# A change to a kernel

A Trainium2 kernel in Tile for eight cores. Each change is traced through the code before it is run; then its result is given, and at the end why.

## The inputs

From the reference program:

~~~python
kernel_name = 'mk_prb_d1_jaxref_r4_0e6463'
~~~

The reference program's inputs, by name, type and shape, before any split over the cores:

~~~text
L0_attn_x: bfloat16 [4, 2048, 256]
L0_attn_Wq: bfloat16 [256, 256]
L0_attn_Wk: bfloat16 [256, 256]
L0_attn_Wv: bfloat16 [256, 256]
L0_attn_Wo: bfloat16 [256, 256]
L0_ffn_w_gate: bfloat16 [704, 256]
L0_ffn_w_up: bfloat16 [704, 256]
L0_ffn_w_down: bfloat16 [256, 704]
~~~

## The kernel

This version passes the check below.

~~~python
import numpy as np
from concourse import mybir
import concourse.bass as bass
F32 = mybir.dt.float32
BF16 = mybir.dt.bfloat16
F16 = mybir.dt.float16
ACT = mybir.ActivationFunctionType
ALU = mybir.AluOpType
AX = mybir.AxisListType
GROUPS = [list(range(8))]
def input_shard_spec():
    ab = ("core_a", "core_b")
    abh = ("core_a", "core_b", "hbm")
    return {
        "L0_attn_x": (ab, None, None),
        "L0_ffn_w_gate": (abh, None),
        "L0_ffn_w_up": (abh, None),
        "L0_ffn_w_down": ("hbm", ab),
    }
def _tables():
    inv = 1.0 / 10000.0 ** (np.arange(8, dtype=np.float64) / 8)
    cos = np.zeros((2, 128, 2048), np.float16)
    sin = np.zeros((2, 128, 2048), np.float16)
    smask = np.zeros((2, 64, 128), np.float32)
    for h in range(2):
        pos = np.zeros(2048)
        for kb in range(16):
            i = np.arange(64)
            pos[kb * 128 : kb * 128 + 64] = 128 * kb + 2 * i + h
            pos[kb * 128 + 64 : kb * 128 + 128] = 128 * kb + 2 * i + 1 - h
        ang = pos[None, :] * inv[:, None]
        for d in range(16):
            sg = -1.0 if d < 8 else 1.0
            for hd in range(8):
                cos[h, hd * 16 + d] = np.cos(ang[d % 8])
                sin[h, hd * 16 + d] = sg * np.sin(ang[d % 8])
        kp = pos[:128]
        qp = pos[:64]
        ok = kp[:, None] <= qp[None, :]
        smask[h] = np.where(ok.T, 0.0, -65000.0)
    return cos, sin, smask
def _banks(qa, qb):
    kbs = [(kb, max(64 * kb, qa), qb) for kb in range(qb // 64)]
    if qa == 0:
        kbs = kbs[1:] + kbs[:1]
    total = sum(q1 - q0 for _, q0, q1 in kbs) // 64
    n = -(-total // 8)
    widths = [64 * (total * (i + 1) // n - total * i // n) for i in range(n)]
    widths.sort()
    out = []
    todo = list(kbs)
    for w in widths:
        row, c = [], 0
        while c < w:
            kb, q0, q1 = todo.pop(0)
            q2 = min(q1, q0 + w - c)
            row.append((kb, c, q0, q2))
            c += q2 - q0
            if q2 < q1:
                todo.insert(0, (kb, q2, q1))
        for r in range(4):
            out.append((w, [(r, *x) for x in row]))
    return out
def _units(banks, sizes):
    units = []
    i = 0
    while i < len(banks):
        n = next(sizes)
        units.append((n, banks[i : i + n]))
        i += n
    return units
def kernel(tc, ins, outs):
    nc = tc.nc
    x = ins["L0_attn_x"]
    out = outs[0]
    V, S, G, T = nc.vector, nc.scalar, nc.gpsimd, nc.tensor
    U16, U32, I32 = mybir.dt.uint16, mybir.dt.uint32, mybir.dt.int32
    cos_np, sin_np, sm_np = _tables()
    import itertools
    import ml_dtypes
    d_cs = nc.inline_tensor(np.stack([cos_np, sin_np], axis=2), "c_cs")
    sm4 = np.concatenate([sm_np.reshape(2, 2, 32, 128).transpose(0, 2, 1, 3)] * 4, axis=1)
    smx = np.concatenate([sm4.reshape(2, 128, 256), np.concatenate([sm_np, sm_np], axis=1)], axis=2)
    d_sm = nc.inline_tensor(smx.astype(np.float16), "c_sm")
    d_idh = nc.inline_tensor(np.eye(128, dtype=np.float16), "c_idh")
    d_idb = nc.inline_tensor(np.eye(128).astype(ml_dtypes.bfloat16), "c_idb")
    blk = np.zeros((128, 8), np.float32)
    for i in range(128):
        blk[i, i // 16] = 2.86**2 / 256.0
    d_blk = nc.inline_tensor(blk, "c_blk")
    pid = nc.sync.partition_id()
    par = nc.sync.snap(pid % 2)
    from contextlib import ExitStack
    with ExitStack() as es:
        pool = lambda name, bufs=1, **k: es.enter_context(tc.sbuf_pool(name=name, bufs=bufs, **k))
        per = pool("per")
        ps_a = es.enter_context(tc.psum_pool(name="ps_a", bufs=1))
        ps_b = es.enter_context(tc.psum_pool(name="ps_b", bufs=1))
        ps_pv = es.enter_context(tc.psum_pool(name="ps_pv", bufs=1))
        ps_m = es.enter_context(tc.psum_pool(name="ps_m", bufs=2))
        tmp = pool("tmp", 2)
        ppool = pool("ppool", 2)
        fpool = pool("fpool", 2)
        load = [0.0]
        def mm(o, w, r, tile_position=None, **k):
            load[0] += r.free_size() * w.partition_size() * min(1.0, max(w.free_size(), 32) / 128) / 128
            if tile_position is not None:
                k["tile_position"] = tile_position
            T.matmul(o, w, r, **k)
        def tr(o, i, d):
            load[0] += i.partition_size() * i.partition_size() / 128
            T.transpose(o, i, d)
        wz = per.tile([128, 512], BF16, name="wz")
        V.memset(wz[:].bitcast(U32), 0)
        one64 = per.tile([128, 64], BF16, name="one64")
        V.memset(one64[:], 1.0)
        def warm(n, ps):
            for _ in range(n):
                mm(ps, wz[:, 0:128], wz[:, 0 : ps.free_size()], start=True, stop=True)
        xs = per.tile([128, 2, 8, 256], BF16, name="xs")
        xv = x[0, :, :].rearrange("(t p two) c -> two p t c", p=128, two=2)
        cs = per.tile([128, 2, 2048], F16, name="cs", tag="cs_wall")
        cosT, sinT = cs[:, 0, :], cs[:, 1, :]
        idh = per.tile([128, 128], F16, name="idh")
        idb = per.tile([128, 128], BF16, name="idb")
        smt = per.tile([128, 3, 128], F16, name="smt")
        sm16 = smt[:, 2, :]
        blkm = per.tile([128, 8], F32, name="blkm")
        wload = {}
        def load_x(t0, n):
            nc.sync.dma_start(out=xs[:, 0, t0 : t0 + n, :], in_=xv[bass.ds(par, 1), :, t0 : t0 + n, :].squeeze(0))
            nc.sync.dma_start(out=xs[:, 1, t0 : t0 + n, :], in_=xv[bass.ds(1 - par, 1), :, t0 : t0 + n, :].squeeze(0))
        def load_w(n, eng):
            w = per.tile([128, 2, 256], BF16, name="w" + n)
            eng.dma_start(out=w[:], in_=ins["L0_attn_W" + n][:, :].rearrange("(m p) c -> p m c", p=128))
            wload[n] = w
        load_x(0, 2)
        nc.scalar.dma_start(out=idb[:], in_=d_idb[:, :])
        load_w("k", nc.scalar)
        load_x(2, 2)
        load_w("q", nc.scalar)
        nc.scalar.dma_start(out=idh[:], in_=d_idh[:, :])
        load_w("v", nc.scalar)
        nc.sync.dma_start(out=cs[:, :, 0:1024], in_=d_cs[bass.ds(par, 1), :, :, 0:1024].squeeze(0))
        nc.sync.dma_start(out=blkm[:], in_=d_blk[:, :])
        nc.sync.dma_start(out=smt[:].rearrange("p a k -> p (a k)"), in_=d_sm[bass.ds(par, 1), :, :].squeeze(0))
        wsh = per.tile([128, 688], BF16, name="wsh")
        G.memset(wsh[:].bitcast(U32), 0)
        def late_loads():
            load_x(4, 4)
            nc.sync.dma_start(out=wsh[0:88, 0:256], in_=ins["L0_ffn_w_gate"][:, :])
            nc.sync.dma_start(out=wsh[0:88, 256:512], in_=ins["L0_ffn_w_up"][:, :])
            nc.sync.dma_start(out=wsh[:, 512:688], in_=ins["L0_ffn_w_down"][:, :])
            nc.sync.dma_start(out=cs[:, :, 1024:2048], in_=d_cs[bass.ds(par, 1), :, :, 1024:2048].squeeze(0))
            load_w("o", nc.sync)
        Kaug = [per.tile([128, 2048], F16, name=f"Kaug{g}") for g in range(4)]
        Qz = [per.tile([128, 1024], F16, name=f"Qz{g}") for g in range(4)]
        Vt = per.tile([128, 16, 16, 32], BF16, name="Vt")
        ONES16 = 0x3C003C00
        for g in range(2):
            G.memset(Kaug[g][:].bitcast(U32), ONES16)
            G.memset(Qz[g][:].bitcast(U32), 0)
        vt32 = Vt[:].rearrange("p b h d -> p (b h d)").bitcast(U32).rearrange("p (x d) -> p x d", d=16)
        G.memset(vt32[:, 0:128, 8:16], 0x3F803F80)
        for g in range(2, 4):
            G.memset(Kaug[g][:].bitcast(U32), ONES16)
            G.memset(Qz[g][:].bitcast(U32), 0)
        G.memset(vt32[:, 128:256, 8:16], 0x3F803F80)
        wT = {}
        def wtr(n, pp=None):
            pst = (pp or ps_m).tile([128, 2, 256], BF16, name="pst", tag="m" if pp is None else "pv")
            for kc in range(2):
                for m in range(2):
                    tr(pst[:, kc, m * 128 : m * 128 + 128], wload[n][:, m, kc * 128 : kc * 128 + 128], idb[:])
            wt = per.tile([128, 2, 256], BF16, name="wT" + n)
            S.copy(wt[:], pst[:])
            wT[n] = wt[:]
            if n in ("k", "q"):
                wr = per.tile([128, 2, 16, 2, 8], BF16, name="wR" + n)
                pv = pst[:].rearrange("p k (h two d) -> p k h two d", two=2, d=8)
                for a in range(2):
                    S.copy(
                        wr[:, :, :, a, :].rearrange("p k h d -> p (k h) d"),
                        pv[:, :, :, 1 - a, :].rearrange("p k h d -> p (k h) d"),
                    )
                wT[n + "r"] = wr[:].rearrange("p k h two d -> p k (h two d)")
        st = per.tile([128, 2, 8, 6], F32, name="st")
        rstd = per.tile([128, 2, 8], F32, name="rstd")
        nmr = per.tile([128, 2, 8], F32, name="nmr")
        xno = per.tile([128, 8, 256], F16, name="xno")
        xnT = per.tile([128, 2, 2048], F16, name="xnT", tag="xnT_acc")
        def ln_stats(t):
            for o in range(2):
                V.bn_stats(st[:, o, t, :], xs[:, o, t, :])
        def ln_comb(t0, n, fill=()):
            sl = slice(t0, t0 + n)
            f = lambda i: st[:, :, sl, i]
            sm_ = tmp.tile([128, 2, n], F32, name="ln_sm", tag=f"ln_sm{n}")
            dm = tmp.tile([128, 2, n], F32, name="ln_dm", tag=f"ln_dm{n}")
            sv = tmp.tile([128, 2, n], F32, name="ln_sv", tag=f"ln_sv{n}")
            fill = list(fill)
            def gap():
                if fill:
                    fill.pop(0)()
            V.tensor_tensor(dm[:], f(1), f(4), ALU.subtract)
            V.tensor_tensor(sv[:], f(2), f(5), ALU.add)
            V.tensor_tensor(sm_[:], f(1), f(4), ALU.add)
            V.scalar_tensor_tensor(dm[:], dm[:], 0.25, dm[:], ALU.mult, ALU.mult)
            V.tensor_scalar(sv[:], sv[:], 1.0 / 256.0, 1e-5, ALU.mult, ALU.add)
            gap()
            V.tensor_tensor(sv[:], sv[:], dm[:], ALU.add)
            gap()
            r = rstd[:, :, sl]
            V.tensor_scalar(r.bitcast(I32), sv[:].bitcast(I32), -0.5, float(0x5F3759DF), ALU.mult, ALU.add)
            gap()
            for _ in range(2):
                V.tensor_tensor(dm[:], r, r, ALU.mult)
                gap()
                V.scalar_tensor_tensor(dm[:], dm[:], -0.5, sv[:], ALU.mult, ALU.mult)
                gap()
                V.scalar_tensor_tensor(r, dm[:], 1.5, r, ALU.add, ALU.mult)
            V.scalar_tensor_tensor(nmr[:, :, sl], sm_[:], -0.5, r, ALU.mult, ALU.mult)
            for f_ in fill:
                f_()
        def xn_tr(t, eng, act, pp=None):
            ps = (pp or ps_m).tile([128, 2, 2, 2, 64], F16, name="psx", tag="m" if pp is None else "pv")
            for o in range(2):
                if o == 0:
                    xn = xno[:, t, :]
                else:
                    xn = tmp.tile([128, 256], F16, name="xn", bufs=4)[:]
                V.tensor_scalar(xn, xs[:, o, t, :], rstd[:, o, t : t + 1], nmr[:, o, t : t + 1], ALU.mult, ALU.add)
                for kc in range(2):
                    tr(ps[:, kc, :, o, :], xn[:, kc * 128 : kc * 128 + 128], idh[:])
            dst = xnT[:, :, t * 256 : t * 256 + 256]
            src = ps[:].rearrange("p k a o i -> p k (a o i)")
            if act:
                S.copy(dst, src)
            else:
                V.tensor_copy(dst, src)
        KQd = per.tile([128, 2, 3072], F16, name="KQd", tag="KQd_every")
        Kd = [KQd[:, m, 0:2048] for m in range(2)]
        Qd = [KQd[:, m, 2048:3072] for m in range(2)]
        own = lambda ap: ap.rearrange("p (b o i) -> p b o i", o=2, i=64)[:, :, 0, :]
        aqs = {}
        def proj(n, m, c, act, banks=None):
            t1 = tmp.tile([128, 512], F16, name="rp1")
            t2 = tmp.tile([128, 512], F16, name="rp2")
            if n == "k":
                cc, sn = cosT[:, 512 * c : 512 * c + 512], sinT[:, 512 * c : 512 * c + 512]
                dst = Kd[m][:, 512 * c : 512 * c + 512]
                r = lambda ap: ap
            else:
                cc, sn = own(cosT[:, 1024 * c : 1024 * c + 1024]), own(sinT[:, 1024 * c : 1024 * c + 1024])
                dst = Qd[m][:, 512 * c : 512 * c + 512]
                r = lambda ap: ap.rearrange("p (b i) -> p b i", i=64)
            def half(v):
                w = (wT[n], wT[n + "r"])[v]
                ps = ps_m.tile([128, 512], F32, name="psq", tag="m") if banks is None else banks[v]
                for kc in range(2):
                    if n == "k":
                        rhs = xnT[:, kc, 512 * c : 512 * c + 512]
                    else:
                        rhs = own(xnT[:, kc, 1024 * c : 1024 * c + 1024])
                    mm(ps[:], w[:, kc, 128 * m : 128 * m + 128], rhs, start=kc == 0, stop=kc == 1)
                tt = (t1, t2)[v]
                if v == 1 and act:
                    tb = tmp.tile([128, 512], F16, name="rp3")
                    S.copy(tb[:], ps[:])
                    V.tensor_tensor(r(tt[:]), r(tb[:]), sn, ALU.mult)
                else:
                    V.tensor_tensor(r(tt[:]), r(ps[:]), (cc, sn)[v], ALU.mult)
            half(0)
            yield
            half(1)
            V.tensor_tensor(dst, t1[:], t2[:], ALU.add)
            if n == "q":
                aq = tmp.tile([128, 512], BF16, name="aq")
                if act:
                    S.activation(aq[:], dst, ACT.Square)
                else:
                    V.tensor_tensor(aq[:], dst, dst, ALU.mult)
                aqs[m, c] = aq
            cl = slice(512 * c, 512 * c + 512)
            for gg in range(2):
                g = 2 * m + gg
                eng = nc.gpsimd if gg and act else nc.sync
                for r_ in range(4):
                    src = (Kd if n == "k" else Qd)[m][64 * gg + 16 * r_ : 64 * gg + 16 * r_ + 16, cl]
                    eng.dma_start(out=(Kaug if n == "k" else Qz)[g][32 * r_ : 32 * r_ + 16, cl], in_=src)
        def set_c(src, m, c0, c1):
            for gg in range(2):
                nc.sync.dma_start(out=Qz[2 * m + gg][16::32, c0:c1], in_=src[4 * gg : 4 * gg + 4, :])
        wc = [None, None]
        kas = {}
        def ksum(m, act):
            ka = tmp.tile([128, 1], F32, name="ka")
            jk = tmp.tile([128, 256], F32, name="jk", bufs=1)
            k0 = Kd[m][:, 0:256]
            if act:
                S.activation(jk[:], k0, ACT.Square, accum_out=ka[:])
            else:
                V.scalar_tensor_tensor(jk[:], k0, 1.0, k0, ALU.mult, ALU.mult, accum_out=ka[:])
            kas[m] = ka
        def cvec(m, c):
            if c == 0:
                w = per.tile([128, 8], BF16, name=f"wc{m}")
                V.tensor_scalar(w[:], blkm[:, 0:8], kas[m][:], None, ALU.mult)
                wc[m] = w
            aq = aqs[m, c]
            ps = ps_m.tile([128, 4, 8], F32, name="psc", tag="m")
            for qt in range(4):
                mm(ps[:, qt, :], aq[:, 128 * qt : 128 * qt + 128], wc[m][:], start=True, stop=True)
            rt = tmp.tile([128, 4, 8], I32, name="rt")
            V.tensor_scalar(rt[:], ps[:].bitcast(I32), 0.5, float(127 << 22), ALU.mult, ALU.add)
            c16 = tmp.tile([128, 4, 8], F16, name="c16")
            V.tensor_scalar(c16[:], rt[:].bitcast(F32), -1.0, None, ALU.mult)
            yield
            ps2 = ps_m.tile([8, 512], F16, name="psc2", tag="m")
            for qt in range(4):
                tr(ps2[:, 128 * qt : 128 * qt + 128], c16[:, qt, :], idh[:])
            cr = tmp.tile([8, 512], F16, name="cr")
            V.tensor_copy(cr[:], ps2[:])
            q0 = 64 if c == 0 else 0
            set_c(cr[:, q0:512], m, 512 * c + q0, 512 * c + 512)
        def first_max(m):
            cf = tmp.tile([64, 8], F16, name="cf")
            for gg in range(2):
                g = 2 * m + gg
                sc = tmp.tile([64, 4, 128], F32, name="sc")
                for r in range(4):
                    ps = ps_m.tile([64, 128], F32, name="psf", tag="m")
                    rows = slice(32 * r, 32 * r + 16)
                    mm(ps[:], Qz[g][rows, 0:64], Kaug[g][rows, 0:128], start=True, stop=True)
                    V.tensor_tensor(sc[:, r, :], ps[:], sm16[0:64, :], ALU.add)
                    if r == 1:
                        yield
                V.tensor_reduce(cf[:, 4 * gg : 4 * gg + 4], sc[:], AX.X, ALU.max, negate=True)
                yield
            ps = ps_m.tile([8, 64], F16, name="psft", tag="m")
            tr(ps[:], cf[:], idh[0:64, 0:64])
            cft = tmp.tile([8, 64], F16, name="cft")
            V.tensor_copy(cft[:], ps[:])
            set_c(cft, m, 0, 64)
        def vproj(k2, act, pp=None):
            ps = (pp or ps_m).tile([128, 2, 256], F32, name="psv", tag="m" if pp is None else "pv")
            for a in range(2):
                kb = 2 * k2 + a
                for kc in range(2):
                    mm(
                        ps[:, a, :], xnT[:, kc, kb * 128 : kb * 128 + 128], wT["v"][:, kc, :], start=kc == 0, stop=kc == 1
                    )
            dst = Vt[:, 2 * k2 : 2 * k2 + 2, :, 0:16].rearrange("p b h d -> p (b h) d")
            src = ps[:].rearrange("p b (h d) -> p (b h) d", d=16)
            if act:
                S.copy(dst, src)
            else:
                V.tensor_copy(dst, src)
        O = per.tile([128, 8, 256], BF16, name="O")
        lall = per.tile([128, 4, 8, 4], F32, name="lall")
        def attn_units(tiles):
            sizes = itertools.cycle((3, 2))
            out = []
            for qa, qb in tiles:
                if qb == 64:
                    row = [(256, [(r, 0, 64 * g, 0, 64) for g in range(4)]) for r in range(4)]
                    us = _units(row, sizes)
                    for k, (size, u) in enumerate(us):
                        out.append((qa, qb, -1, size, u, k == 0, k == len(us) - 1))
                    continue
                for g in range(4):
                    us = _units(_banks(qa, qb), sizes)
                    for k, (size, u) in enumerate(us):
                        out.append((qa, qb, g, size, u, k == 0, k == len(us) - 1))
            return out
        def qk(unit):
            qa, qb, g, size, u, _, _ = unit
            n = len(u)
            ps = (ps_a if size == 3 else ps_b).tile([128, size, 512], F32, name="pss", tag="s")
            for level in itertools.zip_longest(*[[(i, *x_) for x_ in segs] for i, (_, segs) in enumerate(u)]):
                level = [x_ for x_ in level if x_]
                for i, r, kb, c0, q0, q1 in level:
                    g_ = g if g >= 0 else c0 // 64
                    mm(
                        ps[:, i, c0 : c0 + q1 - q0],
                        Kaug[g_][32 * r : 32 * r + 32, kb * 128 : kb * 128 + 128],
                        Qz[g_][32 * r : 32 * r + 32, q0:q1],
                        start=True,
                        stop=True,
                    )
                for hh in range(2):
                    for i, r, kb, c0, q0, q1 in level:
                        if q0 == 64 * kb:
                            rows = slice(32 * r, 32 * r + 32)
                            mm(
                                ps[:, i, c0 + 32 * hh : c0 + 32 * hh + 32],
                                smt[rows, hh, :],
                                idh[rows, rows],
                                start=False,
                                stop=True,
                                skip_group_check=True,
                            )
            P = ppool.tile([128, size, 512], BF16, name="P", tag=f"P{size}")
            i = 0
            while i < n:
                k = i
                while k < n and u[k][0] == u[i][0]:
                    k += 1
                S.activation(P[:, i:k, 0 : u[i][0]], ps[:, i:k, 0 : u[i][0]], ACT.Exp, scale=0.25)
                i = k
            return P
        cur = {}
        def pv_mm(unit, P):
            qa, qb, g, size, u, first, last = unit
            if first:
                cur["pv"] = ps_pv.tile([128, 512], F32, name="pv", tag="pv")
                cur["seen"] = [0] * 4
                cur["open"] = True
                cur["cover"] = [set() for _ in range(4)]
                cur["n"] = sum(1 for _, b in _banks(qa, qb) for x_ in b if x_[0] == 0) if g >= 0 else 4
            off = qa // 128 * 128
            pv, seen, nseg = cur["pv"], cur["seen"], cur["n"]
            for level in itertools.zip_longest(*[[(i, *x_) for x_ in segs] for i, (_, segs) in enumerate(u)]):
                for i, r, kb, c0, q0, q1 in [x_ for x_ in level if x_]:
                    seen[r] += 1
                    p0, g_ = (q0 - off, g) if g >= 0 else (c0, c0 // 64)
                    cur["cover"][r].update(range(p0 // 64, (p0 + q1 - q0) // 64))
                    mm(
                        pv[32 * r : 32 * r + 32, p0 : p0 + q1 - q0],
                        Vt[:, kb, 4 * g_ + r, :],
                        P[:, i, c0 : c0 + q1 - q0],
                        start=seen[r] == 1,
                        stop=seen[r] == nseg,
                        tile_position=(0, 32 * r),
                        skip_group_check=True,
                    )
            if last:
                cur["open"] = False
                n = qb - off if g >= 0 else 256
                if qa > off:
                    mm(pv[:, 0:64], idb[:], one64[:], start=False, stop=True, skip_group_check=True)
                U = tmp.tile([128, 512], BF16, name="U")
                V.tensor_copy(U[:, 0:n], pv[:, 0:n])
                return U
        def epilogue(unit, U):
            qa, qb, g = unit[0:3]
            nq = -(-(qb - qa) // 128)
            ut = ps_m.tile([128, 4, 4, 32], BF16, name="ut", tag="m")
            if g < 0:
                for k in range(4):
                    tr(ut[0:64, k, :, :].rearrange("p r d -> p (r d)"), U[:, 64 * k : 64 * k + 64], idb[:])
                rl = tmp.tile([128, 4, 4], F32, name="rl")
                V.tensor_copy(lall[0:64, :, 0, :], ut[0:64, :, :, 16])
                V.reciprocal(rl[0:64], lall[0:64, :, 0, :])
                V.tensor_tensor(
                    O[0:64, 0, :].rearrange("p (g r d) -> p g r d", r=4, d=16),
                    ut[0:64, :, :, 0:16],
                    rl[0:64].unsqueeze(3).broadcast_to([64, 4, 4, 16]),
                    ALU.mult,
                )
                return
            for qt in range(nq):
                tr(ut[:, qt, :, :].rearrange("p r d -> p (r d)"), U[:, qt * 128 : qt * 128 + 128], idb[:])
            qs = slice(qa // 128, qb // 128)
            V.tensor_copy(lall[:, g, qs, :], ut[:, 0:nq, :, 16])
            rl = tmp.tile([128, 4, 4], F32, name="rl")
            V.reciprocal(rl[:, 0:nq, :], lall[:, g, qs, :])
            V.tensor_tensor(
                O[:, qs, 64 * g : 64 * g + 64].rearrange("p q (r d) -> p q r d", d=16),
                ut[:, 0:nq, :, 0:16],
                rl[:, 0:nq, :].unsqueeze(3).broadcast_to([128, nq, 4, 16]),
                ALU.mult,
            )
        b3 = lambda ap: ap.rearrange("p (n k) -> p n k", k=16)
        def scales(src, n, floor, name):
            ab = fpool.tile([128, n], F32, name=name + "ab", tag="qab" + name)
            s = fpool.tile([128, n], F32, name=name + "s", tag="qs" + name)
            iv = fpool.tile([128, n], F32, name=name + "iv", tag="qiv" + name)
            V.tensor_reduce(ab[:], b3(src), AX.X, ALU.max, apply_absolute_value=True)
            V.tensor_scalar(s[:], ab[:], 1.0 / 6.0, floor, ALU.mult, ALU.max)
            V.reciprocal(iv[:], s[:])
            return s, iv
        def quant(dst, src, n, floor, post, name):
            bc = lambda ap: ap.unsqueeze(2).broadcast_to([128, n, 16])
            s, iv = scales(src, n, floor, name)
            t = fpool.tile([128, n * 16], BF16, name=name + "t", tag="qt", bufs=3)
            m = fpool.tile([128, n * 16], BF16, name=name + "m", tag="qm", bufs=2)
            G.tensor_tensor(b3(t[:]), b3(src), bc(iv[:]), ALU.mult)
            yield
            V.tensor_scalar(m[:].bitcast(U16), t[:].bitcast(U16), 0x7FFF, None, ALU.bitwise_and)
            V.tensor_scalar(m[:], m[:], 1.0, 68.0, ALU.max, ALU.mult)
            V.tensor_tensor(t[:], t[:], m[:], ALU.add)
            V.tensor_tensor(t[:], t[:], m[:], ALU.subtract)
            if post != 1.0:
                s2 = fpool.tile([128, n], F32, name=name + "s2", tag="qs2" + name)
                V.tensor_scalar(s2[:], s[:], post, None, ALU.mult)
                s = s2
            G.tensor_tensor(b3(dst), b3(t[:]), bc(s[:]), ALU.mult)
        wq = per.tile([128, 688], BF16, name="wq")
        wl = []
        def wgather():
            wall = per.tile([128, 8, 688], BF16, name="wall", tag="cs_wall")
            wl.append(wall)
            yield from quant(wq[:], wsh[:], 43, 1e-12, 1.0, "w")
            with tc.collective(replica_groups=GROUPS, shared_outs=[wall[:]], sems=1) as cc:
                (recv,) = cc.sems
                inc = cc.remote_dma_broadcast_einops(wall[:], wq[:], remote_sem=recv, repeat="R p f -> S p R f")
                cc.wait_inc(recv, inc, acquire=[wall[:]])
        wguT = per.tile([128, 2, 2, 704], BF16, name="wguT")
        wdn = per.tile([128, 2, 704], BF16, name="wdn")
        wdT = per.tile([128, 6, 256], BF16, name="wdT")
        def wtrans_gu(kc, z):
            wall = wl[0]
            ps = ps_m.tile([128, 704], BF16, name="psw", tag="m")
            for R in range(8):
                tr(
                    ps[:, 88 * R : 88 * R + 88],
                    wall[0:88, R, 256 * z + 128 * kc : 256 * z + 128 * kc + 128],
                    idb[0:88, 0:88],
                )
            V.tensor_copy(wguT[:, kc, z, :], ps[:])
        def wdn_load():
            wall = wl[0]
            for hb in range(2):
                nc.sync.dma_start(
                    out=wdn[:, hb, :].rearrange("p (a c) -> p a c", a=4),
                    in_=wall[:].rearrange("p (a h) c -> p h a c", h=2)[:, hb, :, 512:688],
                )
        def wtrans_d(c):
            ps = ps_m.tile([128, 3, 256], BF16, name="psd", tag="m")
            for k in range(3):
                n = 64 if c + k == 5 else 128
                for hb in range(2):
                    tr(
                        ps[0:n, k, 128 * hb : 128 * hb + 128],
                        wdn[:, hb, 128 * (c + k) : 128 * (c + k) + n],
                        idb[:],
                    )
            if c == 0:
                V.tensor_copy(wdT[:, 0:3, :], ps[:])
            else:
                V.tensor_copy(wdT[:, 3:5, :], ps[:, 0:2, :])
                V.tensor_copy(wdT[0:64, 5, :], ps[0:64, 2, :])
        al = []
        xq = per.tile([128, 8, 256], BF16, name="xq")
        def xquant(t2):
            sl = slice(2 * t2, 2 * t2 + 2)
            f = lambda t: t[:, sl, :].rearrange("p t c -> p (t c)")
            return quant(f(xq), f(xno), 32, 1e-12, 1.0, "x")
        xqT = {}
        def ffn_x(t):
            ps = ps_m.tile([128, 2, 2, 128], BF16, name="psxq", tag="m")
            for a in range(2):
                for kc in range(2):
                    tr(ps[:, a, kc, :], xq[:, t + a, kc * 128 : kc * 128 + 128], idb[:])
            xt = fpool.tile([128, 2, 2, 128], BF16, name="xqT")
            V.tensor_copy(xt[:], ps[:])
            xqT[t], xqT[t + 1] = xt[:, 0], xt[:, 1]
        hqs = {}
        def ffn_gu(t):
            hh = fpool.tile([128, 704], F32, name="hh")
            for c0, c1 in ((0, 256), (256, 512), (512, 704)):
                n = c1 - c0
                pg = ps_m.tile([128, 2, 256], F32, name="pg", tag="m")
                for z in range(2):
                    for kc in range(2):
                        mm(
                            pg[:, z, 0:n], xqT[t][:, kc, :], wguT[:, kc, z, c0:c1], start=kc == 0, stop=kc == 1,
                        )
                th = fpool.tile([128, 256], F32, name="th")
                S.activation(th[:, 0:n], pg[:, 0, 0:n], ACT.Tanh, scale=0.5)
                V.scalar_tensor_tensor(hh[:, c0:c1], th[:, 0:n], 1.0, pg[:, 0, 0:n], ALU.add, ALU.mult)
                V.tensor_tensor(hh[:, c0:c1], hh[:, c0:c1], pg[:, 1, 0:n], ALU.mult)
                yield
            hqs[t] = fpool.tile([128, 704], BF16, name="hq")
            yield from quant(hqs[t][:], hh[:], 44, 2e-12, 0.5, "h")
        def ffn_d(t):
            hq = hqs[t]
            ph = ps_m.tile([128, 6, 128], BF16, name="ph", tag="m")
            for c in range(6):
                n = 64 if c == 5 else 128
                tr(ph[0:n, c, :], hq[:, 128 * c : 128 * c + n], idb[:])
            hqT = fpool.tile([128, 6, 128], BF16, name="hqT")
            V.tensor_copy(hqT[:, 0:5, :], ph[:, 0:5, :])
            V.tensor_copy(hqT[0:64, 5, :], ph[0:64, 5, :])
            yield
            pd = ps_m.tile([128, 256], F32, name="pd", tag="m")
            for c in range(6):
                n = 64 if c == 5 else 128
                mm(pd[:], hqT[0:n, c, :], wdT[0:n, c, :], start=c == 0, stop=c == 5)
            if not al:
                al.append(per.tile([128, 8, 256], F32, name="acc", tag="xnT_acc"))
            V.tensor_tensor(al[0][:, t, :], pd[:], xs[:, 0, t, :], ALU.add)
        def finish(ta, tb, flag=None):
            nt = tb - ta
            flagged = ta == 6 and flag is not None
            if flagged:
                finw = fpool.tile([128, 1, 258], BF16, name="finf", bufs=1)
                fin = finw[:, :, 0:256]
                V.tensor_copy(finw[:, 0, 256:258], flag[:])
            else:
                finw = fin = fpool.tile([128, 4, 256], BF16, name="fin", bufs=2)[:, 0:nt, :]
            for t in range(ta, tb):
                po = ps_m.tile([128, 2, 128], BF16, name="po", tag="m")
                for kc in range(2):
                    tr(po[:, kc, :], O[:, t, kc * 128 : kc * 128 + 128], idb[:])
                OT = fpool.tile([128, 2, 128], BF16, name="OT")
                V.tensor_copy(OT[:], po[:])
                yield
                pw = ps_m.tile([128, 256], F32, name="pw", tag="m")
                for kc in range(2):
                    mm(pw[:], OT[:, kc, :], wT["o"][:, kc, :], start=kc == 0, stop=kc == 1)
                V.tensor_tensor(fin[:, t - ta, :], pw[:], al[0][:, t, :], ALU.add)
                yield
            if (ta, tb) == (0, 4):
                every = per.tile([128, 8, 4, 256], BF16, name="every", tag="KQd_every")[:, :, 0:nt, :]
            elif flagged:
                every = fpool.tile([128, 8, 1, 258], BF16, name="everyf", bufs=1)[:]
                flags.append(every[:, :, 0, 256])
            else:
                every = fpool.tile([128, 8, 1, 256], BF16, name="every1")[:]
            with tc.collective(replica_groups=GROUPS, shared_outs=[every], sems=1) as cc:
                (recv,) = cc.sems
                inc = cc.remote_dma_broadcast_einops(
                    every.rearrange("p r q c -> p r (q c)"),
                    finw.rearrange("p q c -> p (q c)"),
                    remote_sem=recv,
                    repeat="R p f -> S p R f",
                )
                cc.wait_inc(recv, inc, acquire=[every])
            ov = out[:, :, :].rearrange("b (t p two) c -> b two p t c", p=128, two=2)
            for t in range(ta, tb):
                for a in range(2):
                    (nc.scalar if a and tb == 8 else nc.sync).dma_start(
                        out=ov[:, a, :, t, :].rearrange("b p c -> p b c"), in_=every[:, a::2, t - ta, 0:256]
                    )
        flags = []
        def check():
            l = lall[:].rearrange("p g q r -> p (g q r)")
            ok = tmp.tile([128, 128], F32, name="ok", bufs=1)
            cnt = tmp.tile([128, 1], F32, name="okc", bufs=1)
            flag = tmp.tile([128, 2], BF16, name="flag", bufs=1)
            V.tensor_scalar(ok[:], l, 1e-32, None, ALU.is_ge)
            V.scalar_tensor_tensor(ok[:], l, 1e35, ok[:], ALU.is_le, ALU.mult, accum_out=cnt[:])
            V.tensor_scalar(flag[:], cnt[:].broadcast_to([128, 2]), 127.5, None, ALU.is_ge)
            return flag
        def verdict():
            ones = tmp.tile([128, 1], BF16, name="ones", bufs=1)
            V.memset(ones[:], 1.0)
            ps = ps_m.tile([1, 8], F32, name="psfl", tag="m")
            mm(ps[:], ones[:], flags[0], start=True, stop=True)
            tot = tmp.tile([1, 1], F32, name="tot", bufs=1)
            toti = tmp.tile([1, 1], I32, name="toti", bufs=1)
            V.tensor_reduce(tot[:], ps[:], AX.X, ALU.add)
            V.tensor_copy(toti[:], tot[:])
            return nc.values_load(toti[:], min_val=0, max_val=1024)
        def true_max(m):
            for qt in range(8):
                cf = tmp.tile([128, 8], F16, name="cft2", bufs=1)
                for h_ in range(8):
                    g, r = 2 * m + h_ // 4, h_ % 4
                    rows = slice(32 * r, 32 * r + 16)
                    mx = tmp.tile([128, 4], F32, name="mx", bufs=1)
                    nk = 256 * (qt + 1)
                    nch = -(-nk // 512)
                    for c in range(nch):
                        k0, k1 = 512 * c, min(nk, 512 * c + 512)
                        ps = ps_m.tile([128, 512], F32, name="pst2", tag="m")
                        mm(
                            ps[:, 0 : k1 - k0], Qz[g][rows, 128 * qt : 128 * qt + 128], Kaug[g][rows, k0:k1],
                            start=True, stop=True,
                        )
                        sc = tmp.tile([128, 512], F32, name="sc2", tag="sc")
                        n = k1 - k0
                        V.tensor_copy(sc[:, 0:n], ps[:, 0:n])
                        if c == nch - 1:
                            d = 256 * qt - k0
                            V.tensor_tensor(sc[0:64, d : d + 128], sc[0:64, d : d + 128], sm16[0:64, :], ALU.add)
                            V.memset(sc[0:64, d + 128 : d + 256], -65000.0)
                            V.tensor_tensor(
                                sc[64:128, d + 128 : d + 256], sc[64:128, d + 128 : d + 256], sm16[64:128, :], ALU.add
                            )
                        V.tensor_reduce(mx[:, c : c + 1], sc[:, 0:n], AX.X, ALU.max)
                    V.tensor_reduce(cf[:, h_ : h_ + 1], mx[:, 0:nch], AX.X, ALU.max, negate=True)
                ps = ps_m.tile([8, 128], F16, name="psft2", tag="m")
                tr(ps[:], cf[:], idh[:])
                cft = tmp.tile([8, 128], F16, name="cftt", bufs=1)
                V.tensor_copy(cft[:], ps[:])
                set_c(cft, m, 128 * qt, 128 * qt + 128)
        def fallback():
            for m in range(2):
                true_max(m)
            for un in attn_units([(0, 512), (512, 1024)]):
                U = pv_mm(un, qk(un))
                if U is not None:
                    epilogue(un, U)
            for t in range(8):
                run(finish(t, t + 1))
        def run(gen):
            for _ in gen or ():
                pass
        def once(f, *a):
            f(*a)
            yield
        def chain(*gens):
            for g_ in gens:
                yield from g_
        def startup():
            psw = ps_b.tile([128, 2, 512], F32, name="psw0", tag="s")
            warm(6, psw[:, 0, :])
            wtr("k")
            wtr("q", ps_pv)
            wtr("v")
            warm(10, psw[:, 1, :])
            for t in range(4):
                ln_stats(t)
            ln_comb(0, 4)
            for t in range(4):
                xn_tr(t, V, True, ps_pv if t % 2 else None)
                if t in (0, 2):
                    warm(1, psw[:, 0, :])
            one = lambda pp, tag: pp.tile([128, 512], F32, name="psp", tag=tag)[:]
            k0 = proj("k", 0, 0, True, (one(ps_m, "m"), one(ps_a, "s")))
            q0 = proj("q", 0, 0, True, (one(ps_m, "m"), one(ps_pv, "pv")))
            k1 = proj("k", 0, 1, True)
            c0 = cvec(0, 0)
            next(k0)
            run(k0)
            ksum(0, True)
            run(q0)
            warm(4, psw[:, 0, :])
            next(k1)
            next(c0)
            run(c0)
            run(k1)
            for k2 in range(4):
                vproj(k2, True, ps_pv if k2 % 2 else None)
            one2 = lambda pp: pp.tile([128, 512], F32, name="psp", tag="s")[:]
            run(proj("k", 1, 0, True, (one2(ps_a), one(ps_m, "m"))))
            ksum(1, True)
            run(proj("q", 1, 0, True, (one2(ps_b), one(ps_m, "m"))))
            c1 = cvec(1, 0)
            next(c1)
            run(proj("k", 1, 1, True, (one(ps_pv, "pv"), one(ps_m, "m"))))
            run(c1)
            late_loads()
        units = attn_units([(64, 512), (512, 768), (0, 64), (768, 1024)])
        first_unit = {}
        for k, un in enumerate(units):
            first_unit.setdefault((un[0], un[2]), k)
        N = len(units)
        tasks = []
        def task(name, gen, cost, deps=(), gap=1, end=N - 3, gaps=(), start=0):
            tasks.append(dict(name=name, gen=gen, cost=list(cost), deps=deps, gap=gap, end=end, last=-99, done=False))
            tasks[-1]["start"] = start
            tasks[-1]["gaps"] = list(gaps) or [gap] * len(tasks[-1]["cost"])
        e = first_unit[64, 2] - 4
        task("wg", wgather(), (1.3, 1.5), gaps=(1, 5), start=6, end=e)
        e = first_unit[512, 0] - 3
        for t in range(4, 8):
            task(f"s{t}", once(ln_stats, t), (0.7,), end=e)
        task("cb", once(ln_comb, 4, 4), (1.1,), ("s7",), end=e)
        for t in range(4, 8):
            task(f"x{t}", once(xn_tr, t, V, False), (1.1,), ("cb",), end=e)
        task("k02", proj("k", 0, 2, False), (0.6, 1.0), ("x5",), end=e)
        task("q01", proj("q", 0, 1, False), (0.6, 0.6), ("x7",), end=e)
        task("c01", cvec(0, 1), (0.2, 0.6), ("q01",), 5, end=e)
        task("v4", once(vproj, 4, False), (0.6,), ("x4",), end=e)
        task("v5", once(vproj, 5, False), (0.6,), ("x5",), end=e)
        e = first_unit[512, 2] - 3
        task("k12", proj("k", 1, 2, False), (0.6, 0.6), ("x5",), end=e)
        task("q11", proj("q", 1, 1, False), (0.6, 0.6), ("x7",), end=e)
        task("c11", cvec(1, 1), (0.2, 0.6), ("q11",), 5, end=e)
        e = first_unit[0, -1] - 6
        for m in range(2):
            task(f"fm{m}", first_max(m), (0.4, 0.9, 0.4, 0.9, 0.2), start=first_unit[512, 0] + 4 * m, end=e)
        e = first_unit[768, 0] - 3
        task("k03", proj("k", 0, 3, False), (0.6, 0.6), ("x7",), end=e)
        task("k13", proj("k", 1, 3, False), (0.6, 0.6), ("x7",), end=e)
        task("v6", once(vproj, 6, False), (0.6,), ("x6",), end=e)
        task("v7", once(vproj, 7, False), (0.6,), ("x7",), end=e)
        task("wo", once(wtr, "o"), (0.1,))
        for t2 in range(4):
            task(f"xq{t2}", xquant(t2), (0.9, 0.9), gaps=(1, 5), start=first_unit[512, 0])
        for kc in range(2):
            for z in range(2):
                task(f"g{kc}{z}", once(wtrans_gu, kc, z), (0.8,), ("wg",), 12 if kc + z == 0 else 1, start=first_unit[512, 0])
        task("wdl", once(wdn_load), (0.0,), ("g00",))
        task("d0", once(wtrans_d, 0), (0.9,), ("wdl",), 3)
        task("d3", once(wtrans_d, 3), (0.9,), ("wdl",), 3)
        for t in range(8):
            if t % 2 == 0:
                task(f"fx{t}", once(ffn_x, t), (0.6,), (f"xq{t // 2}",), 3)
            task(f"f{t}", ffn_gu(t), (0.8, 0.8, 0.8, 1.2, 1.4), (f"fx{t - t % 2}", "g11"), 1, gaps=(1, 1, 1, 1, 4))
            task(f"h{t}", ffn_d(t), (1.0, 0.4), (f"f{t}", "d3"), 5, gaps=(1, 2))
            if t == 4:
                task("fin0", finish(0, 4), (0.4, 0.4) * 4 + (0,), ("h3",), 1)
            if t == 6:
                for t1 in (4, 5):
                    task(f"fin{t1}", finish(t1, t1 + 1), (0.4, 0.4, 0), ("h5",), 2, start=first_unit[768, 0] + 4, end=N - 3)
        def ready(t, k):
            by = {u["name"]: u for u in tasks}
            return not t["done"] and k >= t["start"] and t["last"] + (t["gaps"][0] if t["gaps"] else 1) <= k and all(
                by[d]["done"] and by[d]["last"] + t["gap"] <= k for d in t["deps"] if d in by
            )
        def advance(t, k):
            t["last"] = k
            if t["gaps"]:
                t["gaps"].pop(0)
            if t["cost"]:
                t["cost"].pop(0)
            try:
                next(t["gen"])
            except StopIteration:
                t["done"] = True
                return
            if not t["cost"]:
                run(t["gen"])
                t["done"] = True
        def background(k, budget):
            spent = 0.0
            stepped = True
            while stepped:
                stepped = False
                for t in tasks:
                    if t["done"]:
                        continue
                    late = t["end"] <= k
                    if late or ready(t, k):
                        c = t["cost"][0] if t["cost"] else 0.0
                        if late:
                            deps = [u for u in tasks if u["name"] in t["deps"] and not u["done"]]
                            t2 = deps[0] if deps else t
                            while not t2["done"]:
                                advance(t2, k)
                        elif spent + 0.5 * c < budget:
                            advance(t, k)
                        else:
                            return
                        spent += c
                        stepped = True
                        break
        def need(k):
            best = 0.0
            ends = sorted({t["end"] for t in tasks if not t["done"]})
            for e_ in ends:
                left = sum(sum(t["cost"]) for t in tasks if not t["done"] and t["end"] <= e_)
                best = max(best, left / max(e_ - k, 1))
            return best
        ET = mybir.EngineType
        if True:
            startup()
        if True:
            Ps = {}
            load[0] = 0.0
            debt = 512.0
            later = []
            def do_pv(k):
                un = units[k]
                U = pv_mm(un, Ps.pop(k))
                if U is not None:
                    later.append(lambda: epilogue(un, U))
                return U is not None
            def flush():
                todo = later[:]
                later.clear()
                for f in todo:
                    f()
            for k in range(0, N + 3, 2):
                deferred = None
                for t in [t for t in tasks if not t["done"] and t["end"] <= k]:
                    background(k, 0.0)
                    break
                if k < N:
                    Ps[k] = qk(units[k])
                flush()
                if 0 <= k - 3 < N:
                    ended = do_pv(k - 3)
                    if ended:
                        deferred = k - 2
                if deferred is None and 0 <= k - 2 < N:
                    do_pv(k - 2)
                if k + 1 < N:
                    Ps[k + 1] = qk(units[k + 1])
                if deferred is not None and deferred < N:
                    do_pv(deferred)
                if k < N:
                    rate = need(k)
                    background(k, rate)
                    flush()
                    background(k + 1, rate)
                    bank_ns = sum(b[0] / 1.2 for u in units[k : k + 2] for b in u[4])
                    debt = min(max(debt + 1.35 * bank_ns - load[0], -400.0), 2048.0)
                    load[0] = 0.0
                    if cur.get("open"):
                        done = [b for b in range(8) if all(b in cv for cv in cur["cover"])]
                        runs = [[b for b in done if a <= b and all(x_ in done for x_ in range(a, b))] for a in done]
                        run_ = max(runs, key=len, default=[])[:4]
                        if len(run_) > 1:
                            cl = slice(64 * run_[0], 64 * run_[-1] + 64)
                            for _ in range(max(0, min(6, int(debt // (64 * len(run_)))))):
                                mm(
                                    cur["pv"][:, cl], wz[:, 0:128], wz[:, 0 : 64 * len(run_)], start=False, stop=False,
                                    skip_group_check=True,
                                )
            flush()
            for t in tasks:
                if not t["done"]:
                    run(t["gen"])
            flag = check()
            run(finish(6, 7, flag))
            run(finish(7, 8))
            passed = verdict()
            with tc.If(passed < 1024):
                fallback()
~~~

## The check

Each version is built for the chip and then run in the instruction-level simulator with its race detector on. The run must end, and the outputs must be finite and agree with the reference within bounds. A version can fail by a data race, a semaphore race, a deadlock, NaN or inf, wrong values, a read of memory that it has not written, or a refusal by the build. The simulator fills memory that was never written with NaN and refuses most reads of bytes that still belong to an earlier tile. Tile gives a tile its slot at its first write; tiles of one tag take their slots in the order in which the code first writes them, while other ready work may be reordered; a deadlock over slots is found when the kernel is built.

## Change 1, to the kernel above

~~~diff
--- before.py
+++ after.py
@@ -325,17 +325,21 @@
             set_c(cr[:, q0:512], m, 512 * c + q0, 512 * c + 512)
         def first_max(m):
             cf = tmp.tile([64, 8], F16, name="cf")
+            qfs = []
             for gg in range(2):
-                g = 2 * m + gg
-                sc = tmp.tile([64, 4, 128], F32, name="sc")
+                qf = tmp.tile([128, 4, 64], F16, name="qf")
+                G.memset(qf[:].rearrange("p r q -> p (r q)").bitcast(U32), 0)
                 for r in range(4):
-                    ps = ps_m.tile([64, 128], F32, name="psf", tag="m")
-                    rows = slice(32 * r, 32 * r + 16)
-                    mm(ps[:], Qz[g][rows, 0:64], Kaug[g][rows, 0:128], start=True, stop=True)
-                    V.tensor_tensor(sc[:, r, :], ps[:], sm16[0:64, :], ALU.add)
-                    if r == 1:
-                        yield
-                V.tensor_reduce(cf[:, 4 * gg : 4 * gg + 4], sc[:], AX.X, ALU.max, negate=True)
+                    G.tensor_copy(qf[32 * r : 32 * r + 16, r, :], Qz[2 * m + gg][32 * r : 32 * r + 16, 0:64])
+                qfs.append(qf)
+            yield
+            for gg in range(2):
+                ps = ps_m.tile([64, 4, 128], F32, name="psf", tag="m")
+                for r in range(4):
+                    mm(ps[:, r, :], qfs[gg][:, r, :], Kaug[2 * m + gg][:, 0:128], start=True, stop=True)
+                for r in range(4):
+                    mm(ps[:, r, :], idh[:, 0:64], sm16, start=False, stop=True, skip_group_check=True)
+                V.tensor_reduce(cf[:, 4 * gg : 4 * gg + 4], ps[:], AX.X, ALU.max, negate=True)
                 yield
             ps = ps_m.tile([8, 64], F16, name="psft", tag="m")
             tr(ps[:], cf[:], idh[0:64, 0:64])
@@ -485,7 +489,7 @@
             s, iv = scales(src, n, floor, name)
             t = fpool.tile([128, n * 16], BF16, name=name + "t", tag="qt", bufs=3)
             m = fpool.tile([128, n * 16], BF16, name=name + "m", tag="qm", bufs=2)
-            G.tensor_tensor(b3(t[:]), b3(src), bc(iv[:]), ALU.mult)
+            V.tensor_tensor(b3(t[:]), b3(src), bc(iv[:]), ALU.mult)
             yield
             V.tensor_scalar(m[:].bitcast(U16), t[:].bitcast(U16), 0x7FFF, None, ALU.bitwise_and)
             V.tensor_scalar(m[:], m[:], 1.0, 68.0, ALU.max, ALU.mult)
@@ -670,7 +674,7 @@
                             ps[:, 0 : k1 - k0], Qz[g][rows, 128 * qt : 128 * qt + 128], Kaug[g][rows, k0:k1],
                             start=True, stop=True,
                         )
-                        sc = tmp.tile([128, 512], F32, name="sc2", tag="sc")
+                        sc = tmp.tile([128, 512], F32, name="sc2", tag="rp3f")
                         n = k1 - k0
                         V.tensor_copy(sc[:, 0:n], ps[:, 0:n])
                         if c == nch - 1:
@@ -773,7 +777,7 @@
         task("c11", cvec(1, 1), (0.2, 0.6), ("q11",), 5, end=e)
         e = first_unit[0, -1] - 6
         for m in range(2):
-            task(f"fm{m}", first_max(m), (0.4, 0.9, 0.4, 0.9, 0.2), start=first_unit[512, 0] + 4 * m, end=e)
+            task(f"fm{m}", first_max(m), (0.0, 0.6, 0.6, 0.2), gaps=(1, 6, 1, 3), start=first_unit[512, 0] + 4 * m, end=e)
         e = first_unit[768, 0] - 3
         task("k03", proj("k", 0, 3, False), (0.6, 0.6), ("x7",), end=e)
         task("k13", proj("k", 1, 3, False), (0.6, 0.6), ("x7",), end=e)
~~~

### Trace

1. The hunks, in order.
 - `first_max`: the row-sliced matmuls, the `sc` tile and the Vector mask add go. In their place come `qf` [128,4,64] F16 (tag `qf`, `tmp`, 2 slots), a Pool memset, four Pool copies out of `Qz`, one `psf` tile [64,4,128] F32 (tag `m`), four score matmuls, four mask matmuls and one reduce from PSUM.
 - `quant`: the first multiply moves from `G` to `V`.
 - `true_max`: `sc2` changes tag from `sc` to `rp3f`.
 - Task `fm`: four costs and `gaps=(1, 6, 1, 3)`.

2. Who fills `qf`? `G.memset(... .bitcast(U32), 0)` covers 4*64*2 = 512 bytes, which is 128 words on all 128 partitions. Then for r = 0..3, rows 32r..32r+15 of column block r get `Qz[2*m+gg]` at the same partitions, columns 0:64. Source and destination partitions agree, so Pool works on each core's own partitions, in SBUF only. Tile orders the copies after the memset. The `Qz` rows come from the DMAs of `proj("q", m, 0, ...)` in `startup`. Every byte of `qf` is written before it is read.

3. Is a contraction over 128 rows equivalent to the old 16-row one? For r = 1, `qfs[gg][:, 1, :]` is nonzero only on rows 32..47. `Kaug[..][:, 0:128]` is ones from the memset plus key rows from the DMAs, all finite. The zeros remove the other heads and the ones rows. The score product is right.

4. Can the `qf` slots deadlock? fm0 holds two tiles from its first step to its matmuls, at least 6 units later. fm1 may start 4 units after fm0, so its first `qf` memset, the third of the tag, waits for fm0's score matmuls, which come later in code. Those matmuls need fm0's `qf`, `Kaug` and a `psf` slot. fm1's first step writes only `qf`, uses no tag `m`, and feeds nothing of fm0. fm0 is listed first, has the earlier start, and under `late` is completed first. No cycle forms; `cf` also has two slots for two tasks.

5. Do the steps of the generator match its costs? One yield after the copies, one after each gg, then the tail: four advances against four costs. `gaps` also has four entries. This closes.

6. Are the new operands legal? `psf` is 4*128*4 = 2048 bytes, one bank. Each matmul has N = 128, M = 64, K = 128, F16 on both sides. For the mask, `idh[:, 0:64]` transposed times `sm16` gives rows 0..63 of `sm16`, the mask of the first 64 queries. The -65000 value fits F16, and products with identity zeros stay finite. The reduce reads one PSUM tensor and writes SBUF. All are legal.

7. Does the mask accumulate onto the scores? For one gg the order is: score r=0, r=1, r=2, r=3, each `start=True`, then mask r=0..3, each `start=False`. The Trainium skill's page "PSUM — Partial Sum Buffer" states that a first matmul clears the written-bits, not the data, over the whole 2 KiB bank in the quadrants it writes. All four outputs share one bank and partitions 0..63, two quadrants. Score r=0 sets columns 0..127; score r=1 clears those bits and sets 128..255; r=2 and r=3 do the same. After r=3 only columns 384..511 hold set bits.

8. Following the masks: mask r=0 goes to columns 0..127 with bits clear, so it overwrites the scores by 0 or about -65000. Masks r=1 and r=2 do the same. Only r=3 adds. The printed `qk` differs: there each bank has one score segment per level and its masks follow before the next start. So in `first_max` the masks of three heads in four replace the scores.

9. What does `cf` hold? Every query allows at least its own key, so the mask row maximum is 0 and `cf` is 0 for r = 0, 1, 2. `set_c(cft, m, 0, 64)` writes 0 instead of minus the true maximum in row 16 of each such head. No later line repairs it before the (0, 64) units.

10. Does a wrong shift change the output? The shift multiplies the ones row of `Kaug` and is common to all keys of a query, so softmax cancels it while `ACT.Exp` with scale 0.25 stays in range. With shift 0, exp sees the raw logits. A logit above about 88 gives inf in fp32; a query with one allowed key and a logit below about -100 gives sum 0, reciprocal inf, and 0 times inf.

11. How large are the logits? The weights' scale is not printed, so this cannot be settled. Evidence in code: `q0 = 64 if c == 0 else 0` keeps the estimate of 2.86 deviations off the first 64 queries and pays for an exact maximum there. `Qz` is zeroed beforehand, so a zero shift would have cost nothing if it sufficed. `check` guards sums between 1e-32 and 1e35. This points to logits of tens or more, where raw exp leaves the range. A general safety design with small logits is the other reading.

12. Would `fallback` save it? `check` sees a sum outside the bounds, `verdict` falls below 1024, and `true_max` recomputes all shifts. But by then `epilogue` has put inf or NaN in `O` rows of tile 0, and `finish(0, 4)` has carried them through `fin` and `every` to `out`. The nonfinite values appear on the way before any rescue.

13. The `quant` multiply on `V`: `t` is BF16, `src` and `iv` are in SBUF, all starting at partition 0, so quadrants agree. `t` was read by `V` next anyway, and Tile generates the waits. This closes.

14. The tag `rp3f`: `sc2` is [128,512] F32, 2048 bytes, and the old `sc` tag had the same size and now has no user. Two slots replace two. `qf` adds 1 KiB. The `sc2` parts read are written by `tensor_copy` over 0:n. This closes.

15. Weighing: slots, operands and ordering hold. The one certain fault is step 7, which loses the scores of three heads in four on every schedule. Its visible effect depends on logit size: harmless if small, overflow or zero sums if large. The forecast is nonfinite values in the first query tile, with a real share left to a silent pass because softmax cancels the shift.

Verdict before the run: it produces NaN or inf (chance of passing: 34 in 100).

### Result

The version produced NaN or inf.

~~~text
concourse.bass_interp.WorkerFailure: Worker process crashed during simulation: 1 (exit code 1), 2 (exit code 1)
Worker 1 raised bass_rust.NonfiniteError: dt.float32@pss_2661_set:[[1536, 128], [512, 3], [1, 256]]_acted has 260 nonfinite elements, 0.26448567708333337%
(The other workers' errors are in this exception's `raised`, and on stderr.)
~~~

## Trying a fix

Steps 7 to 10 found it. The message's 3 banks of 256 columns in pss occur only in the size-3 units of tile (0, 64), heads r = 0, 1, 2, whose `cf` lost its scores; 260 of 98304 exponentials overflowed. Each mask must follow its score before the next `start=True` clears the bank's written-bits, as `qk` arranges.

~~~diff
--- before.py
+++ after.py
@@ -338,5 +338,4 @@
                 for r in range(4):
                     mm(ps[:, r, :], qfs[gg][:, r, :], Kaug[2 * m + gg][:, 0:128], start=True, stop=True)
-                for r in range(4):
                     mm(ps[:, r, :], idh[:, 0:64], sm16, start=False, stop=True, skip_group_check=True)
                 V.tensor_reduce(cf[:, 4 * gg : 4 * gg + 4], ps[:], AX.X, ALU.max, negate=True)
~~~

With score r directly before mask r, the mask's columns have their bits set and it adds. The next `start=True` clears only bits, so finished columns keep their sums for the reduce. Counts, slots, yields and bytes are unchanged. The remaining risk is a hidden fault beyond this point, such as the Pool copies into `qf`, whose cores differ from those of the memset, or a later `rp3f` use. A pass is the likely result. Chance of passing: 87 in 100.

The patched version passed the check.

The pass confirms that pairing each mask with its score keeps the mask additive and the shifts usable; it was not run on a chip. The patch cures the fault and gives up nothing of the change. The other hunks passed with it but were not tested alone. Two phrases need correcting: "the size-3 units of tile (0, 64)" is one unit, and "whose cores differ from those of the memset" fails for r = 0, where both use the same core.

## Why change 1 failed

The rule that decides the case is the PSUM skill page's: a first matmul clears the written-bits of its whole bank in the quadrants it writes, and leaves the data. Before the change each head had its own `psf` tile and `V.tensor_tensor` added the mask on Vector, so no accumulation hung on those bits.

The bits behave so on trn2 too, but `check` rejects sums outside 1e-32 to 1e35, inf and zero among them, `verdict` falls below 1024, and `fallback` recomputes shifts with `true_max`, attention and every output tile (not run). If that path works as written, a chip would replace the first pass by the fallback's result; the checker stops at the first nonfinite value, before the fallback is reached.

The trace in hindsight. Step 7 decided it, with step 8 drawing the overwrite; step 10 gave the overflow. Step 2's ground that Pool works on each core's own partitions does not hold: Pool's cores are counted from an operand's start partition, so for r = 1, 2, 3 the copies run on another core than the one that zeroed those rows, and what protects them is the ordering after the memset that the step also names. The patched version has the same lines, so this is not the cause. Step 11 rested on a guess, since the input scale is not printed; the message settles that unshifted scores do overflow. Step 12 left open that `fallback` rewrites the whole output afterwards, and said only that the nonfinite values come first, which the result confirms. No second fault showed in the patched version's run.

To carry over. When several accumulation groups are packed into one PSUM bank and quadrant, check that each group's accumulating matmuls come before the next group's `start=True`, which clears the written-bits of the whole bank in the quadrants it writes.
